# A change to a kernel

A Trainium2 kernel in raw Bass for eight cores. Each change is traced through the code before it is run; then its result is given, and at the end why.

## The inputs

From the reference program:

~~~python
kernel_name = 'mk_decoder_postln_d2_seqx_r8_70b428'
~~~

The reference program's inputs, by name, type and shape, before any split over the cores:

~~~text
x: float32 [8, 256, 128]
ctx_1024: float32 [8, 512, 128]
L0_attn_Wq: float32 [128, 128]
L0_attn_bq: float32 [128]
L0_attn_Wk: float32 [128, 128]
L0_attn_bk: float32 [128]
L0_attn_Wv: float32 [128, 128]
L0_attn_bv: float32 [128]
L0_attn_Wo: float32 [128, 128]
L0_attn_norm_w: float32 [8]
L0_xattn_Wq: float32 [128, 128]
L0_xattn_bq: float32 [128]
L0_xattn_Wk: float32 [128, 128]
L0_xattn_bk: float32 [128]
L0_xattn_Wv: float32 [128, 128]
L0_xattn_bv: float32 [128]
L0_xattn_Wo: float32 [128, 128]
L0_xattn_bo: float32 [128]
L0_ffn_w1: float32 [512, 128]
L0_ffn_conv_w: float32 [512, 1, 3]
L0_ffn_conv_b: float32 [512]
L0_ffn_w2: float32 [128, 512]
L1_attn_wq: float32 [128, 128]
L1_attn_wk: float32 [128, 128]
L1_attn_wv: float32 [128, 128]
L1_attn_wgq: float32 [128, 64]
L1_attn_wgk: float32 [128, 64]
L1_attn_wgv: float32 [128, 64]
L1_attn_r_out_w: float32 [64, 128]
L1_attn_gate_local_w: float32 [16, 8]
L1_attn_gate_remote_w: float32 [16, 8]
L1_attn_w_out: float32 [128, 128]
L1_xattn_ln_g: float32 [128]
L1_xattn_ln_b: float32 [128]
L1_xattn_cln_g: float32 [128]
L1_xattn_cln_b: float32 [128]
L1_xattn_Wq: float32 [128, 1024]
L1_xattn_Wkv: float32 [128, 128]
L1_xattn_Wo: float32 [1024, 128]
L1_xattn_Wff1: float32 [128, 1024]
L1_xattn_Wff2: float32 [512, 128]
L1_ffn_up: float32 [8, 256, 128]
L1_ffn_gate: float32 [8, 256, 128]
L1_ffn_down: float32 [8, 128, 256]
L1_ffn_router: float32 [8, 128]
L1_ffn_w_up_s: float32 [256, 128]
L1_ffn_w_gate_s: float32 [256, 128]
L1_ffn_w_down_s: float32 [128, 256]
~~~

## The kernel

This version passes the check below. Parts that the changes do not touch are left out, as marked.

~~~python
from contextlib import ExitStack
import numpy as np
import concourse.bass as bass
from concourse import mybir
F32 = mybir.dt.float32
F16 = mybir.dt.float16
BF16 = mybir.dt.bfloat16
ALU = mybir.AluOpType
ACT = mybir.ActivationFunctionType
AX = mybir.AxisListType
NCORES, S, D, SC = 8, 256, 128, 512
P = 128
NT = S // P
NK = SC // P
NH, DH = 16, 8
NG, HG = 4, 4
ROWS = P // HG
ONE_ROW = 3 * DH
HID = 512
NLH, NL = 8, 64
LCH = S // NL
WIN = 32
XH, XD = 16, 64
# ... lines 24 to 33 left out
UNITS = (NG, 2 * NG)
LAYER = sum(UNITS)
LATENT_BANK = (7, 0)
RING = 6
LAG = (3, 3, 3, 2, 3, 5)
LOW_LAG = (1, 2, 2, 0, 2, 2)
PER_GROUP = (1, 2)
# ... lines 41 to 62 stand in the diff
AT_20 = (0, 1, 1, 2, 4, 5)
AT_21 = (0, 1, 4, 4, 4, 5, 8, 8, 12)
def units_before(L, t):
    return LAYER * L + UNITS[0] * t
def groups_before(L, t):
    return NG * (NT * (L - 1) + t)
def tile(t):
    return slice(t * P, t * P + P)
# ... lines 71 to 91 left out
def decoder_program(nc, x, ctx, w, w12, rows, convrows, cst, out):
    with ExitStack() as st:
        def sb(name, shape, dt=F32):
            return st.enter_context(nc.sbuf_tensor(name, shape, dt))
# ... lines 96 to 99 left out
        sig = Signals()
# ... lines 101 to 125 left out
        wsum = sb("wsum", [P, 2])
        wcl = sb("wcl", [P, 4])
        ident = sb("ident", [P, P])
        ident16 = sb("ident16", [P, P], F16)
        identb = sb("identb", [P, P], BF16)
        ones = sb("ones", [P, P])
# ... lines 132 to 138 left out
        def weight(name):
            a, b = W_AT[name]
            return W[:, a:b]
# ... lines 142 to 144 left out
        def const(name):
            a, b = C_AT[name]
            return CST[:, a:b]
# ... lines 148 to 156 left out
        Z = sb("Z", [P, NT, D])
        XT = sb("XT", [P, S])
        ZT = sb("ZT", [P, S])
        XNT = sb("XNT", [P, S])
        CTXT = sb("CTXT", [P, S])
        CNT = sb("CNT", [P, SC])
# ... lines 163 to 169 left out
        QE = view(1, 2048, [NT, NH, ROWS], F16)
        KE = view(1, 2560, [NT, NH, ROWS], F16)
        Q0 = view(1, 3072, [NG, S], F16)
        K0 = view(1, 3584, [NG, S], F16)
        QT = sb("QT", [P, NG, S], F16)
        HL = sb("HL", [P, 2, 2, S], F16)
        SEL = sb("SEL", [P, 2, 2, NG * P], F16)
# ... lines 177 to 183 stand in the diff
        U = view(2, 2 * 1024, [NT, HID])
        HQ = sb("HQ", [P, NT, HID], BF16)
        HT = sb("HT", [P, NT, HID], BF16)
        XP = sb("XP", [P, 2 * NL])
        GQT = sb("GQT", [64, S])
        GKBD = sb("GKBD", [64, NLH * NL])
# ... lines 190 to 217 left out
        PS = st.enter_context(nc.psum_tensor("PS", [P, 8, 512], F32))
        def bank(k, lo=0, n=512):
            return PS[:, k, lo:lo + n]
        def sm(a, n):
            return SM[:, a:a + n]
        STATS, MV, VAR, VAR2, RSTD, RSTD2 = 0, 36, 48, 54, 486, 492
        SSUM, RMS2, QMAX = 64, 128, 416
# ... lines 225 to 236 left out
        def _(sp):
# ... lines 238 to 240 left out
            def load_rows(n):
                a, b = R_AT[R_LOADS[n][0][0]][0], R_AT[R_LOADS[n][-1][0]][1]
                sp.dma_start(R[:, a:b], rows[:, a:b].to_broadcast([P, b - a])).then_inc(sig[f"rows_in{n}"], 16)
# ... lines 244 to 251 left out
            sp.dma_start(CONV.rearrange("p k n -> p (k n)"), convrows.to_broadcast([P, 3 * HID])).then_inc(sig["conv_in"], 16)
# ... lines 253 to 257 left out
            sp.wait_ge(sig["stored"], 16 * NT)
        @block.tensor
# ... lines 260 to 265 stand in the diff
                for t in range(NT):
                    pe.wait_ge(sig[ready], counts[t])
                    ins = tr(bank(k, t * P, P), src[:, t, :], ident[:])
                ins.then_inc(sig[name], 1)
            def transpose_tile(src, t, name, ready, n):
                pe.wait_ge(sig[ready], n)
                tr(bank(t, 0, P), src[:, t, :], ident[:]).then_inc(sig[name], 1)
# ... lines 273 to 301 left out
            def shift_rows(L, t, g):
# ... lines 303 to 310 left out
                tr(bank(t).bitcast(F16)[:, 0:P], NMP[:, t, g, :], ident16[:]).then_inc(sig["nmT_ps"], 1)
            def scores(L, t, i):
                n, g, kt, nq = unit(L, t, i)
                if L:
                    pe.wait_ge(sig["qs"], groups_before(L, t) + g + 1)
                else:
                    pe.wait_ge(sig["k4_0"], t + 1)
                    pe.wait_ge(sig["qkT"], 2 * t + 2)
# ... lines 319 to 325 left out
                if masked:
                    a = 0 if kt == t else P
                    ins = mm(bank(4 + n % 2, 0, HG * nq), identb[:],
                             masks[:, L - 1, KEY_QUERY, a:a + nq].unsqueeze(1).to_broadcast([P, HG, nq]), start=False, stop=True)
                ins.then_inc(sig["st_ps"], 1)
                scored[0] = n + 1
            def weigh(L, t, i):
                n, g, kt, nq = unit(L, t, i)
                pe.wait_ge(sig["plo_pool" if on_pool(L, t, i) else "plo"], LOW_COUNT[L, t, i])
                if i == 0:
# ... lines 336 to 344 stand in the diff
                    for part in (0, 1):
                        w_ = halves(PN[:, n % RING, :], part)[:, j * nq:j * nq + nq]
                        mm(o, w_, v[:, 0, kt, h, 0:ncol], start=(i, j, part) == (0, 0, 0), stop=False, skip_group_check=True)
# ... lines 348 to 353 stand in the diff
                if g < NG:
                    shift_rows(L, t, g)
            def lead(L, t):
                return [lambda: maxima(L, t, 0), lambda: ahead(L, t, 0)]
            def attention(L, t, side=(), at=()):
                for i in range(UNITS[t] + LAG[2 * L + t]):
                    keep_warm((L, t, i))
                    if i < UNITS[t]:
                        if L and i % PER_GROUP[t] == 0:
# ... lines 363 to 377 stand in the diff
            def queries1(t):
                pe.wait_ge(sig["xT"], 2 + t + 1)
                mm(bank(t, P, P), weight("q1"), XT[:, tile(t)], start=True, stop=True).then_inc(sig["qc_ps"], 1)
            def query_stack(t):
                pe.wait_ge(sig["qc"], t + 1)
                stack(6 + t, QUERIES, t).then_inc(sig["q_ps"], 1)
            def maxima(L, t, g):
# ... lines 385 to 391 stand in the diff
            def hidden_bias(t):
                pe.wait_ge(sig["max"], LAYER)
                mm(bank(2 + t), ones[0:1, :], row("cb")[0:1, :], start=True, stop=False)
# ... lines 395 to 402 left out
            pe.wait_ge(sig["ident"], 1)
# ... lines 404 to 406 left out
            for t in range(NT):
                keep_warm(("qkv", t))
                pe.wait_ge(sig["xT"], t + 1)
                mm(bank(2 + t, 0, 384), XT[:, tile(t)], weight("qkv0"), start=True, stop=True).then_inc(sig["qkv_ps"], 1)
            transpose_tiles(CTX, 6, "cT_ps", "ctx_in", (16, 16))
            def stacks(t):
                keep_warm(("stacks", t))
                pe.wait_ge(sig["ident"], 2)
                pe.wait_ge(sig["qe" if t == 0 else "qe_pool"], 1)
                for n, e in enumerate((QE, KE)):
                    for g in range(NG):
                        ins = tr(bank(t).bitcast(F16)[:, (n * NG + g) * P:(n * NG + g) * P + P], e[:, t, HG * g:HG * g + HG, :], ident16[:])
                ins.then_inc(sig["qkT_ps"], 1)
            def keys1():
# ... lines 421 to 427 stand in the diff
                pe.wait_ge(sig["sel"], 1)
                stack(2 + t, KEYS_, t).then_inc(sig["k_ps"], 1)
            def values1():
# ... lines 431 to 443 stand in the diff
            for n, step in enumerate(to_ffn(1)):
                keep_warm(("ffn", n))
# ... lines 446 to 453 left out
                hidden_tap(1, k)
# ... lines 455 to 467 stand in the diff
                for c in range(FFC):
                    ins = tr(bank(4 + t).bitcast(BF16)[:, c * P:c * P + P], HQ[:, t, c * P:c * P + P], identb[:])
# ... lines 470 to 476 left out
            def queries_keys2(t):
# ... lines 478 to 480 left out
                mm(bank(t, 2 * P, P), weight("k2"), XT[:, tile(t)], start=True, stop=True).then_inc(sig["qc_ps"], 1)
# ... lines 482 to 486 left out
            def values2(t):
                pe.wait_ge(sig["wg"], 1)
                pe.wait_ge(sig["q"], 2 + t + 1)
                mm(bank(t, 0, P), XT[:, tile(t)], weight("v2"), start=True, stop=True)
                mm(bank(t, P, 2 * NH), XT[:, tile(t)], WG[:], start=True, stop=True).then_inc(sig["v2_ps"], 1)
            def latent_stacks():
                pe.wait_ge(sig["xp"], 1)
                pe.wait_ge(sig["v2"], 2)
# ... lines 495 to 501 stand in the diff
                if t == 0:
                    pe.wait_ge(sig["k4_2"], 2)
                else:
                    pe.wait_ge(sig["qs"], groups_before(2, 0) + NG)
# ... lines 506 to 517 left out
            def latent_back(t):
                pe.wait_ge(sig["rem"], t + 1)
                tr(PS[0:64, LATENT_BANK[t], 0:P], REM[:, t, :], ident[:]).then_inc(sig["remT_ps"], 1)
            def latent_out(t):
                pe.wait_ge(sig["remT"], t + 1)
                mm(bank(LATENT_BANK[t], 0, P), REMT[:, tile(t)], weight("rout")[0:64, :], start=True, stop=True).then_inc(sig["rem2_ps"], 1)
# ... lines 524 to 654 left out
            for t in range(NT):
                ins = mm(bank(7, t * P, P), FF[:, 3, t * P:t * P + P], weight("ff2")[:, 3 * P:4 * P], start=False, stop=t == NT - 1,
                         skip_group_check=True)
# ... lines 658 to 660 left out
            transpose_tiles(X, 0, "xT_ps", "x5", (1, 2))
            pe.wait_ge(sig["xT"], 7)
# ... lines 663 to 672 stand in the diff
                for t in range(NT):
                    ins = mm(bank(4 + e // 2, (e % 2) * S + t * P, P), OHB[:, t, e:e + 1].to_broadcast([P, P]), identb[:], start=True, stop=True)
                if e % 2:
                    ins.then_inc(sig["mb_ps"], 1)
            for i in range(2):
                for part, c in enumerate((i, 2 + i)):
# ... lines 679 to 700 left out
        def _(act):
            f = nc.scalar.activation
            did = Steps("act_step")
            def nothing():
                pass
            def copy_xT(n, t=None):
                act.wait_ge(sig["xT_ps"], n)
                if t is None:
                    f(XT[:], bank(0, 0, S), ACT.Copy).then_inc(*did("xT"))
# ... lines 710 to 716 stand in the diff
                func, scale, bias = (ACT.Exp, float(DH) ** -0.5, LN_LIFT[:]) if L else (ACT.Square, LIFT / DH, 0.0)
                act.wait_ge(sig["st_ps"], n + 1)
                if n >= RING:
                    act.wait_ge(sig["pv_ps"], n - RING + 1)
                f(PN[:, n % RING, 0:HG * nq], bank(4 + n % 2, 0, HG * nq), func, scale=scale, bias=bias).then_inc(*did("p"))
            def attention(L, t, side=(), at=()):
                for i in range(UNITS[t] + LAG[2 * L + t]):
                    if i < UNITS[t]:
                        weights(L, t, i)
                    for step in [s for s, a in zip(side, at) if a == i]:
                        step()
            def high_queries1(t):
                act.wait_ge(sig["qc_ps"], t + 1)
                f(HL[:, 0, QUERIES, tile(t)], bank(t, P, P), ACT.Identity, bias=column(5)).then_inc(*did("qc_hi"))
            def copy_queries(k, n, t):
# ... lines 732 to 738 stand in the diff
                f(XST[:, 1 + t * P:1 + t * P + P], bank(t, 0, P), ACT.Copy).then_inc(*did("xsT"))
            def to_ffn(t):
                return [lambda: copy_zT(1, t), nothing, lambda: copy_xsT(t)]
# ... lines 742 to 745 left out
            def high_queries(t):
                act.wait_ge(sig["roped" if t == 0 else "roped_pool"], 1)
                for n, (e, parts) in enumerate(((KE, slice(0, 2)), (QE, slice(0, 3, 2)))):
                    f(e[:, t].rearrange("p h (a e) -> p h a e", e=DH)[:, :, parts, :],
                      QR[:, t, (1 - n) * D:(2 - n) * D].rearrange("p (h e) -> p h e", e=DH).unsqueeze(2).to_broadcast([P, NH, 2, DH]),
                      ACT.Copy).then_inc(*did("qkhi"))
# ... lines 752 to 754 left out
            def stacks(t):
                act.wait_ge(sig["qkT_ps"], t + 1)
                for n, dst in ((1, K0), (0, Q0)):
# ... lines 758 to 764 stand in the diff
                f(KS[:, :, tile(t)], bank(2 + t).rearrange("p (g n) -> p g n", g=NG), ACT.Identity, bias=const("one")).then_inc(*did("ks"))
# ... lines 766 to 778 stand in the diff
            for step in to_ffn(1):
                step()
# ... lines 781 to 789 stand in the diff
                act.wait_ge(sig["hT_ps"], t + 1)
                f(HT[:, t, :], bank(4 + t).bitcast(BF16)[:, 0:512], ACT.Copy).then_inc(*did("hT"))
            def high_parts2(t):
                act.wait_ge(sig["qc_ps"], 2 + t + 1)
                f(HL[:, 0, :, tile(t)], bank(t, P, 2 * P).rearrange("p (a n) -> p a n", a=2), ACT.Copy).then_inc(*did("qc_hi"))
            def gates2(t):
                act.wait_ge(sig["v2"], t + 1)
                f(GATE[:, t], bank(t, P, 2 * NH), ACT.Tanh, scale=0.5).then_inc(*did("gate"))
# ... lines 798 to 800 left out
            def latent_copy(t):
                act.wait_ge(sig["lpT_ps"], t + 1)
                f(LPT[:, t], bank(LATENT_BANK[t]), ACT.Copy).then_inc(*did("lpT"))
            def latent_back(t):
                act.wait_ge(sig["remT_ps"], t + 1)
                f(REMT[:, tile(t)], PS[0:64, LATENT_BANK[t], 0:P], ACT.Copy).then_inc(*did("remT"))
            def latent_out(t):
                act.wait_ge(sig["rem2_ps"], t + 1)
                f(REMO[:, t], bank(LATENT_BANK[t], 0, P), ACT.Copy).then_inc(*did("remo"))
# ... lines 810 to 839 left out
            def wide_row(c):
                act.wait_ge(sig["row_ps"], c + 1)
                f(QX[0:1, c, :], PS[0:1, 6, :], ACT.Copy).then_inc(*did("row"))
            def wide_exp(c, kt):
                act.wait_ge(sig["sx_ps"], NK * c + kt + 1)
                if c >= 2 and kt == 0:
                    act.wait_ge(sig["pvx_ps"], c - 1)
                f(PX[:, c % 2, kt, :], bank(3 + (NK * c + kt) % 2), ACT.Exp, scale=float(XD) ** -0.5, bias=LN_LIFT[:]).then_inc(*did("px"))
            def wide_oT(c):
                act.wait_ge(sig["oT_ps"], c + 1)
                f(OT[:, c, :], bank(6, 0, S), ACT.Copy).then_inc(*did("oT"))
# ... lines 851 to 855 left out
            for c in range(NP + 2):
                for kt in range(NK):
# ... lines 858 to 862 left out
                    if c < NP:
                        wide_exp(c, kt)
                if 2 <= c:
                    wide_oT(c - 2)
# ... lines 867 to 873 stand in the diff
                f(THM[:, i, :], bank(i, S, S), ACT.Tanh, scale=0.5).then_inc(*did("thm"))
        @block.gpsimd
        def _(pool):
            g_ = nc.gpsimd
            did = Steps("pool_step")
            def settle():
                pool.wait_ge(*did.latest())
            for m in (ident, identb, ident16):
                g_.memset(m[:], 0.0).then_inc(*did())
            g_.memset(LN_LIFT[:], float(np.log(LIFT))).then_inc(*did("lift_set"))
            pool.wait_ge(sig["pool_step"], 3)
            for m, name in ((ident, "ident"), (identb, "pool_set"), (ident16, "ident")):
                g_.affine_select(out=m[:], in_=m[:], compare_op=ALU.not_equal, fill=1.0, base=0, pattern=[[-1, P]],
# ... lines 887 to 894 stand in the diff
                    g_.tensor_tensor(sm(RSTD2 + b, width), sm(VAR2 + b, width), powm[:, 0:width], ALU.pow).then_inc(*did("rstd2"))
                g_.tensor_tensor(sm(RSTD + b, width), sm(VAR + b, width), powm[:, 0:width], ALU.pow).then_inc(*did("rstd"))
            def low_parts(L, t, i):
# ... lines 898 to 908 stand in the diff
                    if i < UNITS[t] and on_pool(L, t, i):
                        low_parts(L, t, i)
                    for step in [s for s, a in zip(side, at) if a == i]:
                        step()
            def nothing():
# ... lines 914 to 916 left out
            g_.memset(masks[:], 0.0).then_inc(*did())
            g_.memset(NMP[:], 0.0).then_inc(*did())
            settle()
            shapes = ((KEY_QUERY, 256, 1, 0), (QUERY_KEY0, 128, -1, 0), (QUERY_KEY1, 256, -1, P))
            for l in range(2):
                for k, n, sign, base in shapes:
                    m = masks[:, l, k, 0:n]
                    g_.affine_select(out=m, in_=m, compare_op=ALU.is_ge, fill=NEG, base=base,
                                     pattern=[[sign, n]], channel_multiplier=-sign).then_inc(*did())
            settle()
            for k, n, sign, base in shapes:
                m = masks[:, 1, k, 0:n]
                g_.affine_select(out=m, in_=m, compare_op=ALU.is_ge, fill=NEG, base=WIN - 1 - base,
                                 pattern=[[-sign, n]], channel_multiplier=sign).then_inc(*did("pool_set" if k == QUERY_KEY1 else None))
            g_.memset(VBD[:], 0.0).then_inc(*did())
            g_.memset(maskl[:], 0.0).then_inc(*did())
            g_.memset(V65[:], 1.0).then_inc(*did())
# ... lines 934 to 1004 left out
        def _(dve):
            v = nc.vector
            did = Steps("dve_step")
            def settle():
                dve.wait_ge(*did.latest())
            def norm_stats(src, tiles, block=0, again=False):
# ... lines 1011 to 1021 left out
                v.tensor_scalar(sm(VAR + b, n), var, EPS, None, ALU.add).then_inc(*did("var"))
                return did.count["var"]
            def norm_apply(dst, src, tiles, n, name, root=None):
                dve.wait_ge(sig["rstd" if root is None else "rstd2"], n)
                for t in tiles:
                    v.tensor_scalar(dst[:, t, :], src[:, t, :], sm(MV + 2 * t, 1), sm((RSTD if root is None else root) + t, 1), ALU.subtract, ALU.mult).then_inc(*did(name))
# ... lines 1028 to 1042 left out
            def head_stacks(L, t, src):
                for j in range(HG):
                    v.tensor_scalar(K4[L % 2][:, j, :, tile(t)], src[:, :, tile(t)], const("head")[:, j:j + 1], None, ALU.mult).then_inc(
                        *did(f"k4_{L}" if j == HG - 1 else None))
# ... lines 1047 to 1057 stand in the diff
                    maxima(L, t, g + 1)
                if g < NG:
                    shift(L, t, g)
            def lead(L, t):
                return [lambda: maxima(L, t, 0), lambda: ahead(L, t, 0)]
            def attention(L, t, side=(), at=()):
                for i in range(UNITS[t] + LAG[2 * L + t]):
                    if L and i < UNITS[t] and i % PER_GROUP[t] == 0:
                        ahead(L, t, i // PER_GROUP[t] + 1)
                    n = i - LOW_LAG[2 * L + t]
                    if 0 <= n < UNITS[t] and not on_pool(L, t, n):
                        low_parts(L, t, n)
                    for step in [s for s, a in zip(side, at) if a == i]:
                        step()
# ... lines 1072 to 1083 left out
            def weighed(L, t):
                dve.wait_ge(sig["pv_ps"], units_before(L, t) + UNITS[t])
                return bank(6 + t, 0, NH * 9).rearrange("p (h e) -> p h e", e=9), Z[:, t, :].rearrange("p (h e) -> p h e", e=DH)
            def nothing():
# ... lines 1088 to 1119 left out
            def rotated():
# ... lines 1121 to 1132 left out
                v.tensor_tensor(KE[:, 0, :, 16:24], kk, KE[:, 0, :, 0:8], ALU.subtract).then_inc(*did())
                dve.wait_ge(sig["qkhi"], 2)
                v.tensor_tensor(QE[:, 0, :, 8:16], qq, QE[:, 0, :, 0:8], ALU.subtract).then_inc(*did("qe"))
            def first_stacks(t):
                dve.wait_ge(sig["qkT"], 2 * t + 1)
                head_stacks(0, t, K0)
            def squared_norms():
                dve.wait_ge(sig["sq"], NT)
                v.tensor_reduce(sm(SSUM, 64), SQ[:].rearrange("p t (a e) -> p (t a) e", e=DH), AX.X, ALU.add).then_inc(*did())
                v.tensor_tensor(sm(QMAX, 64), sm(QMAX, 64), sm(QMAX, 64), ALU.mult).then_inc(*did())
                settle()
                v.tensor_scalar(sm(SSUM, 64), sm(SSUM, 64), 1.0 / DH, RMS_EPS, ALU.mult, ALU.add).then_inc(*did())
                settle()
                v.reciprocal(sm(SSUM, 64), sm(SSUM, 64)).then_inc(*did())
                settle()
# ... lines 1148 to 1168 stand in the diff
            def last_values():
                dve.wait_ge(sig["v1_hi"], 1)
                v.tensor_tensor(v9[1][1], V1.rearrange("p t (h e) -> p t h e", h=NH), v9[1][0], ALU.subtract).then_inc(*did("v1"))
            def weight_sums():
                dve.wait_ge(sig["w12_in"], 16)
                for n in range(2):
# ... lines 1175 to 1188 stand in the diff
                                       op0=ALU.add, op1=ALU.subtract).then_inc(*did("qc"))
            def to_second(t):
                return [lambda: first_out(t), lambda: residual(0, t), lambda: norm_apply(X, Y, (t,), norms[0, t], "x1"),
                        lambda: low_queries1(t), nothing]
            def second_stacks():
                dve.wait_ge(sig["ks"], 2)
                for j in range(HG):
                    v.tensor_scalar(K4[1][:, j], KS[:], const("head")[:, j:j + 1], None, ALU.mult).then_inc(*did("k4_1" if j == HG - 1 else None))
# ... lines 1197 to 1206 left out
            def second_out(t):
                src, z = weighed(1, t)
                v.reciprocal(sm(REC + 16 * t, 16), src[:, :, DH]).then_inc(*did())
                settle()
                v.tensor_tensor(z, src[:, :, 0:DH], sm(REC + 16 * t, 16).unsqueeze(2).to_broadcast([P, NH, DH]), ALU.mult).then_inc(*did("z"))
# ... lines 1212 to 1241 left out
            for t in range(NK):
                b = CTX_BLOCK + t
                v.tensor_scalar(CN[:, t, :], CTX[:, t, :], sm(MV + 2 * b, 1), sm(RSTD + b, 1), ALU.subtract, ALU.mult).then_inc(
                    *did("cn" if t == NK - 1 else None))
            for t in range(NT):
# ... lines 1247 to 1249 left out
                v.tensor_reduce(sm(AMAX + t, 1), U[:, t, :], AX.X, ALU.max, apply_absolute_value=True).then_inc(*did())
# ... lines 1251 to 1253 left out
                v.tensor_scalar(U[:, t, :], U[:, t, :], sm(SCALE + t, 1), ROUND, ALU.mult, ALU.add).then_inc(*did())
                settle()
                v.tensor_scalar(HQ[:, t, :], U[:, t, :], -ROUND, None, ALU.add).then_inc(*did("hq"))
            def wide_keys():
                dve.wait_ge(sig["khi"], 1)
# ... lines 1259 to 1265 stand in the diff
                v.tensor_tensor(V65[:, 1, :, 0:XD], vps, V65[:, 0, :, 0:XD], ALU.subtract).then_inc(*did("xkv"))
            wide_keys()
            for t in range(NT):
                dve.wait_ge(sig["f_ps"], t + 1)
                v.scalar_tensor_tensor(out=Y[:, t, :], in0=bank(t, 0, P), scalar=sm(DESCALE + t, 1), in1=X[:, t, :],
# ... lines 1271 to 1277 left out
            def chunk_sums(t):
                dve.wait_ge(sig["xT"], 4 + t + 1)
                a = slice(t * NL // 2, (t + 1) * NL // 2)
                v.tensor_reduce(XP[:, a], XT[:, tile(t)].rearrange("p (n a) -> p n a", a=LCH), AX.X, ALU.add).then_inc(*did())
                if t:
                    settle()
                    v.tensor_copy(XP[:, NL:2 * NL], XP[:, 0:NL]).then_inc(*did("xp"))
            def low_parts2(t):
                dve.wait_ge(sig["qc_hi"], 2 + t + 1)
                v.tensor_tensor(HL[:, 1, :, tile(t)], bank(t, P, 2 * P).rearrange("p (a n) -> p a n", a=2), HL[:, 0, :, tile(t)],
                                ALU.subtract).then_inc(*did("qc"))
            def keys2(t):
                dve.wait_ge(sig["k_ps"], 2 + t + 1)
                v.tensor_scalar(KS[:, :, tile(t)], bank(6 + t).rearrange("p (g n) -> p g n", g=NG), const("one"), None, ALU.add).then_inc(*did())
                settle()
                head_stacks(2, t, KS)
            def values2(t):
                dve.wait_ge(sig["v2_ps"], t + 1)
                ps = bank(t, 0, P).rearrange("p (h e) -> p h e", e=DH)
                v.tensor_copy(v9[2][0][:, t], ps).then_inc(*did())
# ... lines 1298 to 1304 stand in the diff
                    vals = PS[r, 1, S + NL:S + 2 * NL].rearrange("p (c b e) -> p c b e", c=4, b=2)[:, :, a, :]
                    v.tensor_scalar(VBD[r, :, 9 * a:9 * a + 8], vals, 1.0 / LCH, None, ALU.mult).then_inc(*did())
                v.tensor_tensor(GKBD[:].rearrange("p (h n) -> p h n", h=NLH), PS[0:64, 1, S:S + NL].unsqueeze(1).to_broadcast([64, NLH, NL]),
                                const("latm")[0:64, :].unsqueeze(2).to_broadcast([64, NLH, NL]), ALU.mult).then_inc(*did("latkv"))
            def latent_less_max(t):
                dve.wait_ge(sig["ls_ps"], t + 1)
                lsc = bank(LATENT_BANK[t]).rearrange("p (h n) -> p h n", n=NL)
                v.tensor_reduce(sm(LMAX + 8 * t, 8), lsc, AX.X, ALU.max).then_inc(*did())
                settle()
                v.tensor_tensor(LP[:, t].rearrange("p (h n) -> p h n", n=NL), lsc, sm(LMAX + 8 * t, 8).unsqueeze(2).to_broadcast([P, NLH, NL]),
                                ALU.subtract).then_inc(*did("ls"))
# ... lines 1316 to 1325 left out
            def remote():
                dve.wait_ge(sig["gate"], NT)
                v.tensor_scalar(sm(GSIG, 32 * NT), GATE[:].rearrange("p t n -> p (t n)"), 1.0, 0.5, ALU.add, ALU.mult).then_inc(*did())
# ... lines 1329 to 1333 left out
            def third_out(t):
                src, z = weighed(2, t)
# ... lines 1336 to 1416 left out
            dve.wait_ge(sig["y_ps"], NT)
# ... lines 1418 to 1424 stand in the diff
            idx = const("idx").unsqueeze(1).to_broadcast([P, NT, NE])
            v.tensor_reduce(mx, lg, AX.X, ALU.max).then_inc(*did())
            settle()
            v.tensor_tensor(eq, lg, mx.unsqueeze(2).to_broadcast([P, NT, NE]), ALU.is_equal).then_inc(*did())
# ... lines 1429 to 1433 left out
            v.tensor_tensor(eq, idx, first.unsqueeze(2).to_broadcast([P, NT, NE]), ALU.is_equal).then_inc(*did())
# ... lines 1435 to 1463 left out
def kernel(**inputs):
# ... lines 1465 to 1467 left out
    def chunks(a):
        return a.reshape(-1, P, a.shape[1]).transpose(1, 0, 2).reshape(P, -1)
    def cat(*a):
        return np.concatenate(a, axis=1)
    wkv = g["L1_xattn_Wkv"]
# ... lines 1473 to 1479 stand in the diff
        q2=g["L1_attn_wq"], k2=g["L1_attn_wk"], v2=g["L1_attn_wv"],
        gq=g["L1_attn_wgq"], gk=g["L1_attn_wgk"], gv=g["L1_attn_wgv"],
        rout=np.concatenate([g["L1_attn_r_out_w"]] * 2, axis=0), o2=g["L1_attn_w_out"],
        xk=cat(wkv[:, 0:XD], wkv[:, 0:XD]), xv=wkv[:, XD:], xq=np.concatenate([xq, xq], axis=2).reshape(D, XH * P),
        xo=chunks(g["L1_xattn_Wo"]), ff1=g["L1_xattn_Wff1"], ff2=chunks(g["L1_xattn_Wff2"]),
        router=g["L1_ffn_router"].T, ugs=cat(g["L1_ffn_w_up_s"].T, g["L1_ffn_w_gate_s"].T), downs=chunks(g["L1_ffn_w_down_s"].T),
# ... lines 1486 to 1500 left out
    constants = dict(
# ... lines 1502 to 1504 left out
        tri=p[:, None] <= p[None, :],
# ... lines 1506 to 1517 left out
    ins = {k: nc.dram_tensor(f"in_{k}", a.shape, mybir.dt.from_np(a.dtype), kind="ExternalInput").ap() for k, a in per_core[0].items()}
# ... lines 1519 to 1523 left out
~~~

## The check

Each version is built for the chip and then run in the instruction-level simulator with its race detector on. The run must end, and the outputs must be finite and agree with the reference within bounds. A version can fail by a data race, a semaphore race, a deadlock, NaN or inf, wrong values, a read of memory that it has not written, or a refusal by the build. The simulator fills memory that was never written with NaN and refuses most reads of bytes that still belong to an earlier tile.

## Change 1, to the kernel above

~~~diff
--- before.py
+++ after.py
@@ -41,22 +41,32 @@
 def unit(L, t, i):
     g, kt = (i, 0) if t == 0 else (i // 2, i % 2 if L < 2 else 1 - i % 2)
     return LAYER * L + UNITS[0] * t + i, g, kt, WIN if (L, t, kt) == (2, 1, 0) else P
-ON_POOL = (10, 236, 2, 178, 2, 204)
+ON_POOL = (10, 170, 2, 178, 2, 204)
 def on_pool(L, t, i):
     return ON_POOL[2 * L + t] >> i & 1 == 1
+def on_diagonal(t, i):
+    return t == 0 or i % 2 == 1
+SINGLE_PS = {name: n + 1 for n, name in enumerate(("kc", "rmsT", "v1", "wsum", "cnT", "xk", "xv", "g", "rt", "us"))}
 LOW_COUNT, low_made = {}, [0, 0]
-for L_ in range(3):
+for L_ in (1, 2):
     for t_ in range(2):
         for i_ in range(UNITS[t_]):
             low_made[on_pool(L_, t_, i_)] += 1
             LOW_COUNT[L_, t_, i_] = low_made[on_pool(L_, t_, i_)]
+CAUSAL_COUNT, causal_made = {}, [0, 0]
+for t_ in range(2):
+    for i_ in range(UNITS[t_]):
+        if on_diagonal(t_, i_):
+            causal_made[on_pool(0, t_, i_)] += 1
+            CAUSAL_COUNT[t_, i_] = causal_made[on_pool(0, t_, i_)]
+HEAD_STEP = HG * ROWS + DH
 FILL = {
     'start': 10, ('qkv', 1): 1, ('stacks', 0): 28, ('stacks', 1): 1, (0, 0, 0): 49, (0, 0, 1): 8, (0, 0, 5): 8, (1, 0, 4): 2,
     (1, 0, 5): 2, (1, 1, 5): 12, (1, 1, 6): 12, (1, 1, 7): 24, (1, 1, 8): 24, (1, 1, 9): 12, (1, 1, 10): 12, (2, 1, 4): 12,
     (2, 1, 5): 2, (2, 1, 6): 1, (2, 1, 7): 2, (2, 1, 8): 10, (2, 1, 9): 8, (2, 1, 10): 4, ('ffn', 2): 27, 'hidden': 1,
     ('window', 0): 43, ('window', 4): 11, ('to_wide', 0): 8, ('to_wide', 1): 4, ('to_wide', 2): 34, 'norm': 34,
 }
-AT_00 = (0, 2, 3)
+AT_00 = (0, 2, 3, 4)
 AT_01 = (2, 2, 5, 5, 6, 6, 7, 1, 1, 2, 3, 4, 8, 8, 10)
 AT_10 = (0, 1, 3, 4, 5, 5, 6, 6)
 AT_11 = (0, 3, 4, 9, 0, 1, 3, 9)
@@ -177,7 +187,10 @@
         KS = sb("KS", [P, NG, S], F16)
         K4 = [sb("K4", [P, HG, NG, S], F16), view(4, 0, [HG, NG, S], F16)]
         V0 = sb("V0", [P, NT, D])
-        V9 = [sb(f"V9_{n}", [P, 2, NT, NH, DH + 1], F16) for n in range(3)]
+        V9 = {n: sb(f"V9_{n}", [P, 2, NT, NH, DH + 1], F16) for n in (1, 2)}
+        VP = sb("VP", [P, NT, NG * HEAD_STEP])
+        RMST = sb("RMST", [P, S])
+        RMSQ = sb("RMSQ", [P, NT, P])
         NMP = sb("NMP", [P, NT, NG, P], F16)
         PN = view(3, 0, [RING, 512])
         TH = view(2, 1 * 1024, [NT, HID])
@@ -260,6 +273,11 @@
         def _(pe):
             mm = nc.tensor.matmul
             tr = nc.tensor.transpose
+            done_once = [0]
+            def single(name):
+                done_once[0] += 1
+                assert SINGLE_PS[name] == done_once[0]
+                return sig["single_ps"], 1
             def nothing():
                 pass
             def transpose_tiles(src, k, name, ready, counts):
@@ -336,9 +354,7 @@
                     pe.wait_ge(sig[f"v{L}"], NT if (L, t) == (2, 1) else 1)
                     if (L, t) == (2, 1):
                         pe.wait_ge(sig["remo"], 1)
-                    if (L, t) == (0, 0):
-                        pe.wait_ge(sig["cT"], 1)
-                ncol, v = (DH + 1 if L else DH), V9[L]
+                ncol, v = DH + 1, V9[L]
                 for j in range(HG):
                     h = HG * g + j
                     o = bank(6 + t, h * 9, ncol)[0:nq]
@@ -348,6 +364,27 @@
                         ins = mm(o[:, 0:DH], w_, v[:, 1, kt, h, 0:DH], start=False, stop=(i, j, part) == (UNITS[t] - 1, HG - 1, 1),
                                  skip_group_check=True)
                 ins.then_inc(sig["pv_ps"], 1)
+            def weigh_squares(t, i):
+                n, g, kt, nq = unit(0, t, i)
+                if on_diagonal(t, i):
+                    pe.wait_ge(sig["causal_pool" if on_pool(0, t, i) else "causal"], CAUSAL_COUNT[t, i])
+                else:
+                    pe.wait_ge(sig["p"], n + 1)
+                if i == 0:
+                    pe.wait_ge(sig["v0"], 1)
+                    if t == 0:
+                        pe.wait_ge(sig["cT"], 1)
+                for j in range(HG):
+                    a = g * HG * ROWS + j * ROWS
+                    ins = mm(PS[j * ROWS:(j + 1) * ROWS, 6 + t, 0:P], VP[:, kt, a:a + ROWS], PN[:, n % RING, j * P:(j + 1) * P],
+                             start=i == 0, stop=i == UNITS[t] - 1, skip_group_check=True)
+                ins.then_inc(sig["pv_ps"], 1)
+            def square_scales():
+                pe.wait_ge(sig["rms"], 1)
+                pe.wait_ge(sig["qkT"], 2)
+                for t in range(NT):
+                    ins = tr(bank(0, t * P, P), RMSQ[:, t, :], ident[:])
+                ins.then_inc(*single("rmsT"))
             def ahead(L, t, g):
                 if g + 1 < NG:
                     maxima(L, t, g + 1)
@@ -363,15 +400,21 @@
                             ahead(L, t, i // PER_GROUP[t] + 1)
                         scores(L, t, i)
                     if i >= LAG[2 * L + t]:
-                        weigh(L, t, i - LAG[2 * L + t])
+                        if L:
+                            weigh(L, t, i - LAG[2 * L + t])
+                        else:
+                            weigh_squares(t, i - LAG[2 * L + t])
                     for step in [s for s, a in zip(side, at) if a == i]:
                         step()
             def out_transpose(L, t):
                 if (L, t) == (2, 0):
                     pe.wait_ge(sig["remo"], 2)
-                transpose_tile(Z, t, "zT_ps", "z", 2 * L + t + 1)
+                transpose_tile(Z, t, "zT_ps", "z", 2 * (L - 1) + t + 1)
             def out_project(L, t):
-                pe.wait_ge(sig["zT"], 2 * L + t + 1)
+                if L:
+                    pe.wait_ge(sig["zT"], 2 * (L - 1) + t + 1)
+                else:
+                    pe.wait_ge(sig["zT0"], t + 1)
                 mm(bank(t, P, P), ZT[:, tile(t)], weight(("o0", "o1", "o2")[L]), start=True, stop=True).then_inc(sig["o_ps"], 1)
             def x_transpose(t, ready, n):
                 transpose_tile(X, t, "xT_ps", ready, t + 1)
@@ -385,7 +428,7 @@
                 for u in range(g * PER_GROUP[t], (g + 1) * PER_GROUP[t]):
                     maxima_scores(L, t, u)
             def to_second(t):
-                return [lambda: out_transpose(0, t), lambda: out_project(0, t), lambda: x_transpose(t, "x1", 0),
+                return [nothing, lambda: out_project(0, t), lambda: x_transpose(t, "x1", 0),
                         lambda: queries1(t), lambda: query_stack(t)]
             def to_ffn(t):
                 return [lambda: out_transpose(1, t), lambda: out_project(1, t), lambda: transpose_tile(Y, t, "xsT_ps", "xs", t + 1)]
@@ -421,7 +464,7 @@
                 pe.wait_ge(sig["cT"], 1)
                 pe.wait_ge(sig["w_in1"], 16)
                 pe.wait_ge(sig["qkv_used"], 1)
-                mm(bank(2, 0, S), weight("k1"), CTXT[:], start=True, stop=True).then_inc(sig["kc_ps"], 1)
+                mm(bank(2, 0, S), weight("k1"), CTXT[:], start=True, stop=True).then_inc(*single("kc"))
             def key_stack(t):
                 pe.wait_ge(sig["kc"], 1)
                 pe.wait_ge(sig["qkv_used"], t + 1)
@@ -431,13 +474,13 @@
                 pe.wait_ge(sig["qkT"], 4)
                 for t in range(NT):
                     ins = mm(bank(1, t * P, P), CTXT[:, tile(t)], weight("v1"), start=True, stop=True)
-                ins.then_inc(sig["v1_ps"], 1)
+                ins.then_inc(*single("v1"))
             def weight_sums():
                 pe.wait_ge(sig["wabs"], 1)
                 pe.wait_ge(sig["v1_raw"], 1)
-                mm(bank(1, 0, 2), ones[:], wsum[:], start=True, stop=True).then_inc(sig["wsum_ps"], 1)
+                mm(bank(1, 0, 2), ones[:], wsum[:], start=True, stop=True).then_inc(*single("wsum"))
             stacks(0)
-            attention(0, 0, [nothing, lambda: stacks(1), keys1], AT_00)
+            attention(0, 0, [nothing, lambda: stacks(1), keys1, square_scales], AT_00)
             attention(0, 1, [lambda: key_stack(0), lambda: key_stack(1), nothing, values1, nothing, nothing, weight_sums] + to_second(0) + lead(1, 0) + to_second(1)[:1], AT_01)
             attention(1, 0, to_second(1)[1:] + lead(1, 1) + to_ffn(0)[:1], AT_10)
             attention(1, 1, [nothing, nothing] + to_ffn(0)[1:] + [nothing] * 3 + [lambda: hidden_bias(0)], AT_11)
@@ -455,13 +498,13 @@
             pe.wait_ge(sig["cn"], 1)
             for k in range(NK):
                 ins = tr(bank(6, k * P, P), CN[:, k, :], ident[:])
-            ins.then_inc(sig["cnT_ps"], 1)
+            ins.then_inc(*single("cnT"))
             pe.wait_ge(sig["cnT"], 1)
             pe.wait_ge(sig["w_in3"], 16)
-            mm(bank(7), weight("xk"), CNT[:], start=True, stop=True).then_inc(sig["xk_ps"], 1)
+            mm(bank(7), weight("xk"), CNT[:], start=True, stop=True).then_inc(*single("xk"))
             for k in range(NK):
                 ins = mm(bank(6, k * XD, XD), CNT[:, k * P:k * P + P], weight("xv"), start=True, stop=True)
-            ins.then_inc(sig["xv_ps"], 1)
+            ins.then_inc(*single("xv"))
             for t in range(NT):
                 keep_warm(("hq", t), 4 + t)
                 pe.wait_ge(sig["hq"], t + 1)
@@ -495,7 +538,7 @@
                 pe.wait_ge(sig["gate"], 2)
                 mm(PS[0:64, 1, 0:S], weight("gq"), XT[:], start=True, stop=True)
                 mm(PS[0:64, 1, S:S + NL], weight("gk"), XP[:, 0:NL], start=True, stop=True)
-                mm(PS[:, 1, S + NL:S + 2 * NL], XP[:], weight("gv"), start=True, stop=True).then_inc(sig["g_ps"], 1)
+                mm(PS[:, 1, S + NL:S + 2 * NL], XP[:], weight("gv"), start=True, stop=True).then_inc(*single("g"))
             def latent_scores(t):
                 pe.wait_ge(sig["gqT"], 1)
                 pe.wait_ge(sig["latent_set"], 1)
@@ -663,10 +706,10 @@
             pe.wait_ge(sig["w_in4"], 16)
             for t in range(NT):
                 ins = mm(bank(1, t * NE, NE), XT[:, t * P:t * P + P], weight("router"), start=True, stop=True)
-            ins.then_inc(sig["rt_ps"], 1)
+            ins.then_inc(*single("rt"))
             for c in range(4):
                 ins = mm(bank(2 + c // 2, (c % 2) * S, S), weight("ugs")[:, c * P:c * P + P], XT[:], start=True, stop=True)
-            ins.then_inc(sig["us_ps"], 1)
+            ins.then_inc(*single("us"))
             keep_warm("chosen", 4)
             pe.wait_ge(sig["oh"], 1)
             for e in range(NE):
@@ -710,7 +753,7 @@
                 else:
                     f(XT[:, tile(t)], bank(t, 0, P), ACT.Copy).then_inc(*did("xT"))
             def copy_zT(L, t):
-                act.wait_ge(sig["zT_ps"], 2 * L + t + 1)
+                act.wait_ge(sig["zT_ps"], 2 * (L - 1) + t + 1)
                 f(ZT[:, tile(t)], bank(t, 0, P), ACT.Copy).then_inc(*did("zT"))
             def weights(L, t, i):
                 n, g, kt, nq = unit(L, t, i)
@@ -732,7 +775,7 @@
                 act.wait_ge(sig["q_ps"], n)
                 f(QT[:, :, tile(t)], bank(k).rearrange("p (g n) -> p g n", g=NG), ACT.Copy).then_inc(*did("q"))
             def to_second(t):
-                return [lambda: copy_zT(0, t), nothing, lambda: copy_xT(2 + t + 1, t), lambda: high_queries1(t),
+                return [nothing, nothing, lambda: copy_xT(2 + t + 1, t), lambda: high_queries1(t),
                         lambda: copy_queries(6 + t, t + 1, t)]
             def copy_xsT(t):
                 act.wait_ge(sig["xsT_ps"], t + 1)
@@ -758,7 +801,7 @@
                     f(dst[:, :, tile(t)], bank(t).bitcast(F16)[:, n * 512:n * 512 + 512].rearrange("p (g n) -> p g n", g=NG),
                       ACT.Copy).then_inc(*did("qkT"))
             def high_keys():
-                act.wait_ge(sig["kc_ps"], 1)
+                act.wait_ge(sig["single_ps"], SINGLE_PS["kc"])
                 f(HL[:, 0, KEYS_, :], bank(2, 0, S), ACT.Identity, bias=column(4)).then_inc(*did("kc_hi"))
             def copy_keys(t):
                 act.wait_ge(sig["k_ps"], t + 1)
@@ -766,13 +809,16 @@
             def high_values():
                 act.wait_ge(sig["v1_raw"], 1)
                 f(V9[1][:, 0, :, :, 0:DH], V1.rearrange("p t (h e) -> p t h e", h=NH), ACT.Copy).then_inc(*did("v1_hi"))
+            def square_scales():
+                act.wait_ge(sig["single_ps"], SINGLE_PS["rmsT"])
+                f(RMST[:], bank(0, 0, S), ACT.Copy).then_inc(*did("rmsT"))
             high_queries(0)
             act.wait_ge(sig["cT_ps"], 1)
             f(CTXT[:], bank(6, 0, S), ACT.Copy).then_inc(*did("cT"))
             stacks(0)
             squares(0)
             squares(1)
-            attention(0, 0, [lambda: high_queries(1), lambda: stacks(1), high_keys], AT_00)
+            attention(0, 0, [lambda: high_queries(1), lambda: stacks(1), high_keys, square_scales], AT_00)
             attention(0, 1, [lambda: copy_keys(0), lambda: copy_keys(1), nothing, nothing, high_values, nothing, nothing] + to_second(0) + [nothing, nothing] + to_second(1)[:1], AT_01)
             attention(1, 0, to_second(1)[1:] + [nothing, nothing] + to_ffn(0)[:1], AT_10)
             attention(1, 1, [nothing, nothing] + to_ffn(0)[1:], AT_11)
@@ -781,9 +827,9 @@
             for t in range(NT):
                 act.wait_ge(sig["h_ps"], t + 1)
                 f(TH[:, t], bank(2 + t), ACT.Tanh, scale=0.5).then_inc(*did("th"))
-            act.wait_ge(sig["cnT_ps"], 1)
+            act.wait_ge(sig["single_ps"], SINGLE_PS["cnT"])
             f(CNT[:], bank(6), ACT.Identity, scale=column(2), bias=column(3)).then_inc(*did("cnT"))
-            act.wait_ge(sig["xk_ps"], 1)
+            act.wait_ge(sig["single_ps"], SINGLE_PS["xk"])
             f(KHL[0:64, :], PS[0:64, 7, :], ACT.Copy).then_inc(*did())
             f(KHX[64:128, :], PS[64:128, 7, :], ACT.Copy).then_inc(*did("khi"))
             for t in range(NT):
@@ -867,7 +913,7 @@
                 if c + 1 < NP:
                     wide_row(c + 1)
             copy_xT(7)
-            act.wait_ge(sig["us_ps"], 1)
+            act.wait_ge(sig["single_ps"], SINGLE_PS["us"])
             f(THS[:].rearrange("p c n -> p (c n)"), bank(3), ACT.Tanh, scale=0.5).then_inc(*did("ths"))
             for i in range(2):
                 act.wait_ge(sig["ug_ps"], i + 1)
@@ -887,8 +933,9 @@
                                  channel_multiplier=1).then_inc(*did(name))
             g_.memset(powm[:], -0.5).then_inc(*did())
             g_.memset(ones[:], 1.0).then_inc(*did("pool_set"))
-            for n in range(3):
+            for n in (1, 2):
                 g_.memset(V9[n][:, 0, :, :, DH:DH + 1], 1.0).then_inc(*did())
+            g_.memset(VP[:], 0.0).then_inc(*did("vp_set"))
             def inverse_root(width, b=0, again=False):
                 pool.wait_ge(sig["var"], did.count.get("rstd", 0) + 1)
                 if again:
@@ -898,11 +945,11 @@
                 n, g, kt, nq = unit(L, t, i)
                 a = PN[:, n % RING, 0:HG * nq]
                 pool.wait_ge(sig["p"], n + 1)
-                if L == 0 and kt == t:
+                if L == 0:
                     a3 = a.rearrange("p (j n) -> p j n", j=HG)
                     g_.affine_select(out=a3, in_=a3, compare_op=ALU.is_ge, fill=0.0, base=0, pattern=[[0, HG], [1, P]],
-                                     channel_multiplier=-1).then_inc(*did())
-                    settle()
+                                     channel_multiplier=-1).then_inc(*did("causal_pool"))
+                    return
                 g_.tensor_tensor(halves(a, 1), a, halves(a, 0), ALU.subtract).then_inc(*did("plo_pool"))
             def attention(L, t, side=(), at=()):
                 for i in range(UNITS[t] + LAG[2 * L + t]):
@@ -1047,11 +1094,13 @@
             def low_parts(L, t, i):
                 n, g, kt, nq = unit(L, t, i)
                 a = PN[:, n % RING, 0:HG * nq]
+                if L == 0 and not on_diagonal(t, i):
+                    return
                 dve.wait_ge(sig["p"], n + 1)
-                if L == 0 and kt == t:
+                if L == 0:
                     a3 = a.rearrange("p (j n) -> p j n", j=HG)
-                    v.tensor_tensor(a3, a3, const("tri").unsqueeze(1).to_broadcast([P, HG, P]), ALU.mult).then_inc(*did())
-                    settle()
+                    v.tensor_tensor(a3, a3, const("tri").unsqueeze(1).to_broadcast([P, HG, P]), ALU.mult).then_inc(*did("causal"))
+                    return
                 v.tensor_tensor(halves(a, 1), a, halves(a, 0), ALU.subtract).then_inc(*did("plo"))
             def ahead(L, t, g):
                 if g + 1 < NG:
@@ -1148,21 +1197,25 @@
                 v.scalar_tensor_tensor(out=sm(RMS2, 64), in0=sm(SSUM, 64), scalar=1.0 / LIFT, in1=sm(QMAX, 64), op0=ALU.mult,
                                        op1=ALU.mult).then_inc(*did())
                 settle()
-            v9 = [[V9[n][:, part, :, :, 0:DH] for part in range(2)] for n in range(3)]
+            v9 = {n: [V9[n][:, part, :, :, 0:DH] for part in range(2)] for n in V9}
             def first_values():
-                v04 = V0[:].rearrange("p t (h e) -> p t h e", e=DH)
-                rk = sm(RMS2, 64).rearrange("p (t a h) -> p t a h", t=NT, a=2)[:, :, 1, :]
-                v.tensor_tensor(v04, v04, rk.unsqueeze(3).to_broadcast([P, NT, NH, DH]), ALU.mult).then_inc(*did())
-                settle()
-                v.tensor_copy(v9[0][0], v04).then_inc(*did())
-                settle()
-                v.tensor_tensor(v9[0][1], v04, v9[0][0], ALU.subtract).then_inc(*did("v0"))
+                dve.wait_ge(sig["vp_set"], 1)
+                for t in range(NT):
+                    places = VP[:, t, :].rearrange("p (g c) -> p g c", c=HEAD_STEP)[:, :, 0:HG * ROWS].rearrange(
+                        "p g (j c) -> p g j c", c=ROWS)[:, :, :, 0:DH]
+                    rk = sm(RMS2 + 32 * t + NH, NH).rearrange("p (g j) -> p g j", j=HG)
+                    v.tensor_tensor(places, V0[:, t].rearrange("p (g j e) -> p g j e", j=HG, e=DH),
+                                    rk.unsqueeze(3).to_broadcast([P, NG, HG, DH]), ALU.mult).then_inc(*did("v0" if t else None))
+                for t in range(NT):
+                    v.tensor_copy(RMSQ[:, t, :].rearrange("p (j g e) -> p j g e", j=HG, e=DH),
+                                  sm(RMS2 + 32 * t, NH).rearrange("p (g j) -> p j g", j=HG).unsqueeze(3).to_broadcast([P, HG, NG, DH])).then_inc(
+                                      *did("rms" if t else None))
             def low_keys():
                 dve.wait_ge(sig["kc_hi"], 1)
                 v.scalar_tensor_tensor(out=HL[:, 1, KEYS_, :], in0=bank(2, 0, S), scalar=column(4), in1=HL[:, 0, KEYS_, :],
                                        op0=ALU.add, op1=ALU.subtract).then_inc(*did("kc"))
             def raw_values1():
-                dve.wait_ge(sig["v1_ps"], 1)
+                dve.wait_ge(sig["single_ps"], SINGLE_PS["v1"])
                 dve.wait_ge(sig["rows_in1"], 16)
                 v.tensor_tensor(V1, bank(1, 0, S).rearrange("p (t n) -> p t n", t=NT), row("bv1").unsqueeze(1).to_broadcast([P, NT, D]),
                                 ALU.add).then_inc(*did("v1_raw"))
@@ -1175,14 +1228,15 @@
                     v.tensor_reduce(wsum[:, n:n + 1], RAW12[:, n * HID:(n + 1) * HID], AX.X, ALU.add,
                                     apply_absolute_value=True).then_inc(*did("wabs" if n else None))
             def weight_scales():
-                dve.wait_ge(sig["wsum_ps"], 1)
+                dve.wait_ge(sig["single_ps"], SINGLE_PS["wsum"])
                 v.tensor_scalar(wcl[:, 0:2], bank(1, 0, 2), 1.0 / (D * HID), 1e-5, ALU.mult, ALU.max).then_inc(*did())
                 settle()
                 v.reciprocal(wcl[:, 2:4], wcl[:, 0:2]).then_inc(*did("wcl"))
                 settle()
             def first_out(t):
-                src, z = weighed(0, t)
-                v.tensor_tensor(z, src[:, :, 0:DH], sm(RMS2 + 32 * t, 16).unsqueeze(2).to_broadcast([P, NH, DH]), ALU.mult).then_inc(*did("z"))
+                dve.wait_ge(sig["pv_ps"], units_before(0, t) + UNITS[t])
+                dve.wait_ge(sig["rmsT"], 1)
+                v.tensor_tensor(ZT[:, tile(t)], bank(6 + t, 0, P), RMST[:, tile(t)], ALU.mult).then_inc(*did("zT0"))
             def low_queries1(t):
                 dve.wait_ge(sig["qc_hi"], t + 1)
                 v.scalar_tensor_tensor(out=HL[:, 1, QUERIES, tile(t)], in0=bank(t, P, P), scalar=column(5), in1=HL[:, 0, QUERIES, tile(t)],
@@ -1259,7 +1313,7 @@
                 dve.wait_ge(sig["wide_set"], 1)
                 v.tensor_tensor(KHL[64:128, :], PS[64:128, 7, :], KHX[64:128, :], ALU.subtract).then_inc(*did())
             def wide_values():
-                dve.wait_ge(sig["xv_ps"], 1)
+                dve.wait_ge(sig["single_ps"], SINGLE_PS["xv"])
                 vps = bank(6, 0, NK * XD).rearrange("p (k d) -> p k d", k=NK)
                 v.tensor_copy(V65[:, 0, :, 0:XD], vps).then_inc(*did())
                 settle()
@@ -1298,7 +1352,7 @@
                 settle()
                 v.tensor_tensor(v9[2][1][:, t], ps, v9[2][0][:, t], ALU.subtract).then_inc(*did("v2"))
             def latent_stacks():
-                dve.wait_ge(sig["g_ps"], 1)
+                dve.wait_ge(sig["single_ps"], SINGLE_PS["g"])
                 dve.wait_ge(sig["latent_set"], 1)
                 for a in range(2):
                     r = slice(64 * a, 64 * a + 64)
@@ -1418,7 +1472,7 @@
             v.tensor_tensor(Y[:], bank(7, 0, S).rearrange("p (t n) -> p t n", t=NT), X[:], ALU.add).then_inc(*did())
             settle()
             norm_apply(X, Y, range(NT), norm_stats(Y, range(NT)), "x5")
-            dve.wait_ge(sig["rt_ps"], 1)
+            dve.wait_ge(sig["single_ps"], SINGLE_PS["rt"])
             lg = bank(1, 0, NT * NE).rearrange("p (t e) -> p t e", t=NT)
             mx, first = sm(LOGMAX, 2), sm(FIRST, 2)
             eq = sm(ONEHOT, 16).rearrange("p (t e) -> p t e", t=NT)
@@ -1473,7 +1527,7 @@
     up, gate, down = g["L1_ffn_up"], g["L1_ffn_gate"], g["L1_ffn_down"]
     xq = g["L1_xattn_Wq"].reshape(D, XH, XD)
     pieces = dict(
-        qkv0=cat(g["L0_attn_Wq"].T, g["L0_attn_Wk"].T, g["L0_attn_Wv"].T), o0=g["L0_attn_Wo"].T,
+        qkv0=cat(g["L0_attn_Wq"].T, g["L0_attn_Wk"].T, g["L0_attn_Wv"].T), o0=g["L0_attn_Wo"].T.reshape(NG, HG, DH, D).transpose(1, 0, 2, 3).reshape(D, D),
         k1=g["L0_xattn_Wk"].T, v1=g["L0_xattn_Wv"].T, q1=g["L0_xattn_Wq"].T, o1=g["L0_xattn_Wo"].T,
         cols=np.stack([g["L1_xattn_ln_g"], g["L1_xattn_ln_b"], g["L1_xattn_cln_g"], g["L1_xattn_cln_b"],
                        g["L0_xattn_bk"], g["L0_xattn_bq"]], axis=1),
~~~

### Trace

1. Hunks in order.
   - ON_POOL[1] goes from 236 to 170. LOW_COUNT covers L=1,2 only. CAUSAL_COUNT, SINGLE_PS and HEAD_STEP=136 are new, and AT_00 gains a 4.
   - V9 loses index 0. VP [P,2,544], RMST [P,256] and RMSQ [P,2,128] arrive in fp32.
   - PE: `single` helper, `weigh_squares` into banks 6 and 7, `square_scales` into bank 0, and `out_project` on `zT0`. `z`, `zT` and `zT_ps` counts shift by 2, and ten single events move to `single_ps`.
   - ACT: matching waits, plus `square_scales` copying bank 0 to RMST.
   - Pool: VP memset (`vp_set`), and causal select with `causal_pool`.
   - DVE: causal multiply (`causal`), `first_values` into VP and RMSQ, `first_out` into ZT.
   - Host: `o0` rows permuted.

2. Can a `single_ps` wait be met by the wrong increment? Only PE increments it. The PE order is:
   - `keys1` at (0,0) i=3 gives 1, and `square_scales` at i=4 gives 2.
   - In (0,1), `values1` at i=5 gives 3 and `weight_sums` at i=7 gives 4.
   - Then cnT 5, xk 6, xv 7, g 8, rt 9, us 10.

   This matches SINGLE_PS, and the `assert` confirms it at trace time. The Trainium skill's TensorE page states that matmuls start and complete in program order, so value n means event n has finished. Closed.

3. Do the causal counts match their producers? 10 is bits 1 and 3; 170 is bits 1, 3, 5 and 7.
   - t=0: DVE makes i=0 (1) and i=2 (2). Pool makes i=1 (1) and i=3 (2).
   - t=1: diagonal units are odd i, all on Pool, counts 3, 4, 5, 6. Even i go to DVE, whose `low_parts` returns at `if L == 0 and not on_diagonal(t, i)`. PE waits `p` n+1 there instead.
   - `plo` and `plo_pool` are now incremented only for L=1,2, and LOW_COUNT restarts from zero for those.

   Counts agree. The dropped `settle()` guarded the following subtract on the same slot, and that subtract is gone too.

4. Does the VP indexing select the right values? The writer places (g,j,e) at 136g+32j+e. PE reads 32 columns from a=128g+32j. The data sits at a+8g+e, so column 8g+e of the window.
   - g=0, j=0: a=0, data 0..7, output row e.
   - g=2, j=1: a=288, data at 304..311, columns 16..23, output rows 48..55.
   - g=3, j=3: a=480, data at 504..511, rows 120..127. The window ends at 512, inside 544.

   Another block lies at 128g'+32j'+(8g'+e) with 8g'+e<32, so it falls in its own window. The remaining columns are zero from `g_.memset(VP[:], 0.0)`. Output row = 32j+8g+e.

5. Does accumulation over g survive? Each j writes PSUM partitions 32j..32j+31, one quadrant. `start=i == 0` clears that quadrant's bits for bank 6+t only. By the Trainium skill's PSUM page, the zero region is the bank times the quadrants written, so four starts in one bank do not clear one another. Units i=1.. add values on their own 8 rows and zeros elsewhere. Correct for i=0, 3 and 7.

6. Is the matmul operand legal? Stationary VP is [128,32] fp32, moving PN is [128,128] fp32 (view with the default dtype), output fp32 at partitions 0, 32, 64, 96. The TensorE page allows column tiles at those starts. How the builder fills in the tile position is not shown; no printed line contradicts it.

7. Are RMST and `o0` in the same row order? RMSQ column (j g e) is 32j+8g+e, filled from RMS2+32t+(4g+j). That is the a=0 half, as the old `first_out` used. Keys use RMS2+32t+16, the old a=1. Transposing gives [row, query], and `first_out` multiplies bank 6+t by it. `o0` reshaped (NG,HG,DH,D) and transposed (1,0,2,3) has row 32j+8g+e. All agree.

8. Is every new buffer written before its read?
   - VP: Pool memset → `vp_set` → DVE → `v0` → PE.
   - RMSQ: DVE → `rms` → PE. `squared_norms` ends with `settle()` before RMS2 is read.
   - RMST: ACT → `rmsT` → DVE.
   - ZT: DVE → `zT0` → PE.
   - PN: ACT fills all 512 columns before any mask.

   Closed.

9. Does bank 0 collide? `stacks(0)` output is read by ACT until `qkT`=2, and `square_scales` waits for that. The next printed PE write there is `out_project(0,0)`, gated by `zT0`, which DVE raises after waiting `rmsT`, raised by ACT's read. `keep_warm` at (0,0,5) comes between; its bank is in a left-out line. The passing code runs 49 fills at (0,0,0), before the `qkT` wait, while bank 0 still holds unread stack data, which speaks against bank 0.

10. Do the removed Z transpose and `zT` wait leave holes? ACT's overwrite of ZT in layer 1 follows `zT_ps`, which PE issues after `out_project(0,t)`. Bank 6 is rewritten by `query_stack(0)` after `qc`, and DVE makes that after `first_out(0)`. Bank 1 for t=1 is gated by `zT0`=2. PN slots are guarded by `pv_ps`, still one per unit. Layers 1 and 2 wait `z`, `zT_ps`, `zT` at 2(L-1)+t+1, giving 1..4, and the matching producers are four. Left-out lines with absolute counts of these names cannot be checked.

11. Is there a cycle at i=3 and i=4? PE at i=3 runs `weigh_squares(0)`, which needs `v0` and `causal`, then `keys1`. ACT issues its fourth weight before waiting for kc. PE at i=4 needs `rms`, which DVE issues right after `v0` without any wait between. ACT's `square_scales` then follows. PE's later units need `p` up to 4, already made. The visible chain ends.

12. Space: +6400 bytes of new tiles, −1152 for the dropped V9, so +5248 per partition. The total cannot be formed from printed lines. Semaphore names fall overall.

13. No printed line gives a fault. The riskiest new access is PE's rewrite of bank 0 after ACT's RMST copy, closed by `dve.wait_ge(sig["rmsT"], 1)` ahead of `zT0`. Remaining doubt is the column-tiled fp32 matmul in the builder, the unseen space total, and unseen counts. The forecast is a pass.

Verdict before the run: it passes the check (chance of passing: 79 in 100).

### Result

The version passed the check. It also gave the right result on a Trainium2 chip.

## Why change 1 passed

A near version deadlocked:

~~~text
DeadlockException: Deadlock detected!
simulate(): machine quiescent with 26 timeline(s) still parked — deadlock:
  core 0 I-2710: parked on SemWait { wait: SyncWait { sync_type: semaphore, id: 124, ant_name: Some("st_ps"), wait_mode: sem_ge_imm, wait_value: Some(7), wait_reg: None }, receive_overhead_ns: 4 }
  core 0 I-280: parked on SemWait { wait: SyncWait { sync_type: semaphore, id: 134, ant_name: Some("zT0"), wait_mode: sem_ge_imm, wait_value: Some(1), wait_reg: None }, receive_overhead_ns: 29 }
[cut]
~~~

From that version to this one:

~~~diff
--- before.py
+++ after.py
@@ -67,5 +67,5 @@
     ('window', 0): 43, ('window', 4): 11, ('to_wide', 0): 8, ('to_wide', 1): 4, ('to_wide', 2): 34, 'norm': 34,
 }
-AT_00 = (0, 2, 3)
+AT_00 = (0, 2, 3, 4)
 AT_01 = (2, 2, 5, 5, 6, 6, 7, 1, 1, 2, 3, 4, 8, 8, 10)
 AT_10 = (0, 1, 3, 4, 5, 5, 6, 6)
@@ -481,6 +481,6 @@
                 mm(bank(1, 0, 2), ones[:], wsum[:], start=True, stop=True).then_inc(*single("wsum"))
             stacks(0)
-            attention(0, 0, [nothing, lambda: stacks(1), keys1], AT_00)
-            attention(0, 1, [lambda: key_stack(0), lambda: key_stack(1), square_scales, values1, nothing, nothing, weight_sums] + to_second(0) + lead(1, 0) + to_second(1)[:1], AT_01)
+            attention(0, 0, [nothing, lambda: stacks(1), keys1, square_scales], AT_00)
+            attention(0, 1, [lambda: key_stack(0), lambda: key_stack(1), nothing, values1, nothing, nothing, weight_sums] + to_second(0) + lead(1, 0) + to_second(1)[:1], AT_01)
             attention(1, 0, to_second(1)[1:] + lead(1, 1) + to_ffn(0)[:1], AT_10)
             attention(1, 1, [nothing, nothing] + to_ffn(0)[1:] + [nothing] * 3 + [lambda: hidden_bias(0)], AT_11)
@@ -819,6 +819,6 @@
             squares(0)
             squares(1)
-            attention(0, 0, [lambda: high_queries(1), lambda: stacks(1), high_keys], AT_00)
-            attention(0, 1, [lambda: copy_keys(0), lambda: copy_keys(1), square_scales, nothing, high_values, nothing, nothing] + to_second(0) + [nothing, nothing] + to_second(1)[:1], AT_01)
+            attention(0, 0, [lambda: high_queries(1), lambda: stacks(1), high_keys, square_scales], AT_00)
+            attention(0, 1, [lambda: copy_keys(0), lambda: copy_keys(1), nothing, nothing, high_values, nothing, nothing] + to_second(0) + [nothing, nothing] + to_second(1)[:1], AT_01)
             attention(1, 0, to_second(1)[1:] + [nothing, nothing] + to_ffn(0)[:1], AT_10)
             attention(1, 1, [nothing, nothing] + to_ffn(0)[1:], AT_11)
~~~

The weak point is the place of `square_scales` in PE's program order. `out_project(0, 0)` is an early step of attention (0,1): `AT_01` gives it i=1, and it waits `zT0` 1. DVE raises `zT0` in `first_out` only after `dve.wait_ge(sig["rmsT"], 1)`. ACT raises `rmsT` only after PE's `square_scales` transposes, through `SINGLE_PS["rmsT"]`. So PE must issue `square_scales` before `out_project(0, 0)` in its queue. The line that does so is `attention(0, 0, [nothing, lambda: stacks(1), keys1, square_scales], AT_00)`, with the added 4 in `AT_00`; ACT's list matches.

The near version had `square_scales` third in the (0,1) lists, so at i=5. The message fits: `zT0` is a new name and its only wait is PE's in `out_project`, so I-280 is PE, parked on `zT0` 1 at i=1 after score units 4 and 5, that is `st_ps` 6. ACT is likely I-2710, parked on `st_ps` 7, its `weights` for unit 6, at i=2. Neither reaches i=5, so `rmsT` never comes. The rule comes from the code: an engine's wait must not need a step placed later in its own queue.

The trace in hindsight. The forecast was right. Step 9 names the decisive chain (`zT0` after `rmsT` after ACT's read), but as a bank guard; step 11 tests a cycle only at i=3 and i=4 of (0,0). Step 9 takes it as given that `square_scales` precedes `out_project(0,0)`; no step tests that order as a condition for progress at i=1 of (0,1), the point where the near version stopped.

Step 1 is false: "ten single events move to `single_ps`". Nine names are replaced; `rmsT` is new. The other counts hold, 6400, 1152 and 5248 bytes included.

Step 6 rested on an unseen `view` default, step 9 partly on `keep_warm`'s unseen bank, step 10 on unseen counts. The pass settles the builder and space doubts; the chip result was also right.

To carry over. When a new producer step is placed in per-engine step lists, find the earliest step on that same queue whose wait depends on it through other engines, and check with the schedule indices that the producer comes first.
